# A change to a kernel

A Trainium2 kernel in raw Bass. Each change is traced through the code before it is run; then its result is given, and at the end why.

## The inputs

From the reference program:

~~~python
kernel_name = 'mk_adj_preln_d2_adj_r2_79a6ce'
~~~

The reference program's inputs, by name, type and shape:

~~~text
x: float32 [4096, 128]
adj: float32 [4096, 4096]
L0_gnn_W0: float32 [128, 128]
L0_gnn_b0: float32 [128]
L0_gnn_W1: float32 [128, 128]
L0_gnn_b1: float32 [128]
L1_gnn_W: float32 [128, 128]
L1_gnn_b: float32 [128]
~~~

## The kernel

This version passes the check below. Parts that the changes do not touch are left out, as marked.

~~~python
from contextlib import ExitStack
import concourse.bass as bass
from concourse import mybir
ALU = mybir.AluOpType
ACT = mybir.ActivationFunctionType
AX_X = mybir.AxisListType.X
F32 = mybir.dt.float32
F32R = mybir.dt.float32r
BF16 = mybir.dt.bfloat16
U8 = mybir.dt.uint8
U16 = mybir.dt.uint16
I32 = mybir.dt.int32
P = 128
EPS_LN = 1e-5
TINY = 2.0 ** -100
SAFE_SCORE = 60.0
def build(nc, x, adj, W0, b0, W1, b1, Wg, bg, out):
    N, E = x.shape
    assert E == P
    BW = 512
    NB = N // BW
    NJ = N // P
    UNITS = NJ // 2
    RT = BW // P
    CW = 512
    CPR = N // CW
    CHUNKS = RT * CPR
    PAIRS = 2
    AHEAD = 4
    SCALE = float(E) ** -0.5
    EPI = 5
    assert CHUNKS == 2 * UNITS and UNITS % PAIRS == 0 and NB % 2 == 0
    h1T_dram = nc.dram_tensor("h1T_scratch", [P, N], F32, kind="Internal").ap()
    x1_dram = nc.dram_tensor("x1_scratch", [N, E], F32, kind="Internal").ap()
    with ExitStack() as ctx:
        base = -(-nc.sbuf_base // 32) * 32
        at = {"next": base}
        SIZE = {F32: 4, F32R: 4, BF16: 2, U8: 1, U16: 2, I32: 4}
        def place(name, shape, dt, offset=None):
            n = SIZE[dt]
            for s in shape[1:]:
                n *= s
            n = -(-n // 32) * 32
            if offset is None:
                offset = at["next"]
                at["next"] += n
            return nc.alloc_sbuf_tensor_at(name, list(shape), dt, offset=offset), offset, offset + n
        adjT, adjT_at, _ = place("adjT", [P, NB, NJ, BW], U8)
        high, high_at, _ = place("high", [P, N], F32R)
        low, low_at, _ = place("low", [P, N], F32R)
        feat, feat_at, _ = place("feat", [P, NJ, P], F32)
        chunk, chunk_at, _ = place("chunk", [P, PAIRS, 2, CW], F32)
        prob, prob_at, _ = place("prob", [P, 2, 2, BW], F32)
        psumR, _, _ = place("prob_sum", [P, BW], F32)
        tA, _, _ = place("tA", [P, BW], F32)
        tB, _, _ = place("tB", [P, BW], F32)
        tC, _, _ = place("tC", [P, BW], F32)
        ident, _, _ = place("ident", [P, P], F32)
        ident_bf, _, _ = place("ident_bf", [P, P], BF16)
        WT_high, _, _ = place("WT_high", [P, 2, P], F32R)
        WT_low, _, _ = place("WT_low", [P, 2, P], F32R)
        row_in_block, _, _ = place("row_in_block", [P, BW], U16)
        junk, _, _ = place("junk", [P, 2, CW], U8)
        deg_part, _, _ = place("deg_part", [P, NB * CHUNKS], F32)
        bias_col, _, _ = place("bias_col", [P, 2], F32)
        tiny_sum, _, _ = place("tiny_sum", [P, 2], F32)
        left_in_block, _, _ = place("left_in_block", [P, NB], F32)
        norm_max, _, _ = place("norm_max", [P, NB], F32)
        all_safe, _, _ = place("all_safe", [P, 1], I32)
        largest, _, _ = place("largest", [P, 1], F32)
        WgT, _, _ = place("WgT", [P, P], F32)
        bg_all, _, _ = place("bg_all", [P, P], F32)
        ones, _, work_end = place("ones", [P, P], F32)
        assert work_end <= nc.sbuf_usable_end, work_end - nc.sbuf_usable_end
        scan = prob[:, 0, :, :]
        row_max, max_all = tA, tB
        x_block, _, o = place("x_block", [P, RT, P], F32, offset=chunk_at)
        stats2, _, o = place("stats2", [P, RT, 6], F32, offset=o)
        stats_all, _, o = place("stats_all", [P, NJ, 6], F32, offset=o)
        mean_var2, _, o = place("mean_var2", [P, NJ, 2], F32, offset=o)
        scal2, _, o = place("scal2", [P, 7, NJ], F32, offset=o)
        deg, droot, dinv, var_eps2, std2, row_scale, row_shift = (scal2[:, k, :] for k in range(7))
        assert o <= prob_at
        blk = NJ * BW
        x_in, _, _ = place("x_in", [P, NJ, P], F32, offset=adjT_at + 7 * blk)
        h_in, _, _ = place("h_in", [P, NJ, P], F32, offset=adjT_at + 6 * blk)
        o = adjT_at + 5 * blk
        w_in, _, o = place("w_in", [P, 3, P], F32, offset=o)
        stats, _, o = place("stats", [P, NJ, 6], F32, offset=o)
        mean_var, _, o = place("mean_var", [P, NJ, 2], F32, offset=o)
        var_eps, _, o = place("var_eps", [P, NJ], F32, offset=o)
        std, _, o = place("std", [P, NJ], F32, offset=o)
        rstd, _, o = place("rstd", [P, NJ], F32, offset=o)
        col0, _, o = place("col0", [P, N // P], F32, offset=o)
        col0_set, _, o = place("col0_set", [P, N // P], F32, offset=o)
        col0_sum, _, o = place("col0_sum", [P, 1], F32, offset=o)
        first_row, _, o = place("first_row", [P, NB], I32, offset=o)
        first_row_f, _, o = place("first_row_f", [P, NB], F32, offset=o)
        assert o <= adjT_at + 6 * blk
        o = high_at
        x1, _, o = place("x1", [P, NJ, P], F32, offset=o)
        part, _, o = place("part", [P, 3, NJ, P], BF16, offset=o)
        adj_bf, _, o = place("adj_bf", [P, 2, 2, BW], BF16, offset=o)
        aggT, _, o = place("aggT", [P, BW], F32, offset=o)
        assert o <= chunk_at
        z, _, o = place("z", [P, 2, RT, P], F32, offset=prob_at)
        res, _, o = place("res", [P, 2, RT, P], F32, offset=o)
        assert o <= prob_at + 16 * BW
        def bank(name, shape):
            return ctx.enter_context(nc.psum_tensor(name, shape, F32))
        pS = bank("pS", [P, 2, 2, BW])
        pAcc = bank("pAcc", [P, 2, BW])
        pMisc = bank("pMisc", [P, BW])
        pT = ctx.enter_context(nc.psum_tensor("pT", [P, 4, 2, P], BF16))
        def sem(name):
            return ctx.enter_context(nc.semaphore(name))
# ... lines 117 to 121 left out
        ident_ready = sem("ident_ready")
# ... lines 123 to 127 left out
        chunk_turned, chunk_summed = sem("chunk_turned"), sem("chunk_summed")
# ... lines 129 to 131 left out
        prob_ready = [sem(f"prob_ready{k}") for k in range(2)]
# ... lines 133 to 150 left out
        deg_step, deg_ready = sem("deg_step"), sem("deg_ready")
        var2_ready, std2_ready, scale_step, scale_ready = sem("var2_ready"), sem("std2_ready"), sem("scale_step"), sem("scale_ready")
        x1_loaded = [sem(f"x1_loaded{k}") for k in range(NB)]
        z_made, part0_ready, rest_made, part1_ready, part2_ready = (
            sem("z_made"), sem("part0_ready"), sem("rest_made"), sem("part1_ready"), sem("part2_ready"))
        x1_biased = sem("x1_biased")
        adj_wide, adj_used, agg_kept = sem("adj_wide"), sem("adj_used"), sem("agg_kept")
        res_made, res_ready = sem("res_made"), sem("res_ready")
        res_stored = [sem(f"res_stored{k}") for k in range(2)]
        def is_int(v):
            return isinstance(v, int)
        def wait(eng, s, value):
            if is_int(value):
                if value > 0:
                    eng.wait_ge(s, value)
            else:
                eng.wait_ge(s, value)
# ... lines 168 to 179 left out
        def one_by_one(eng, body):
# ... lines 181 to 183 left out
            body(NB - 1, False)
        def second_attention(eng, plain, guarded):
            eng.wait_ge(range_known, 1)
            safe = eng.value_load(all_safe[0:1, 0:1], min_val=0, max_val=1)
            with eng.If(safe == 1):
                plain()
            with eng.Else():
                guarded()
            eng.end_ifs()
# ... lines 193 to 197 left out
        turned = pT[:, :, :, :].rearrange("p t c i -> p t (c i)")
        def adj_unit(b, u):
            if is_int(b):
                return adjT[:, b, 2 * u:2 * u + 2, :]
            return adjT[:, bass.ds(b, 1), 2 * u:2 * u + 2, :].rearrange("p a t i -> p (a t) i")
        def over_pairs(eng, body):
            for par in range(2):
                body(par, par)
            with eng.Fori(1, NB // 2) as turn:
                for par in range(2):
                    body(turn * 2 + par, par)
        GROUPS = NJ // 4
        LN = 4
        LT = NJ // LN
        def group_bank(grp):
            return pS[:, (grp // 2) % 2, grp % 2, :]
        def feat_bank(L, grp):
            return pAcc[:, grp % 2, :] if L == 0 else group_bank(grp)
        BATCH = ((0, (NB - 1) * RT), ((NB - 1) * RT, NB * RT))
        ctx.enter_context(nc.allow_non_contiguous_dma(reason="one column of adj"))
        block = ctx.enter_context(nc.Block())
        @block.sync
        def _(sp):
            def load_unit(b, u):
                q, it = u // 2, 2 * (u % 2)
                if u >= PAIRS or not is_int(b):
                    wait(sp, chunk_turned, b * UNITS + u - PAIRS + 1)
                    wait(sp, chunk_summed, b * UNITS + u - PAIRS + 1)
                rows = adj[bass.ds(b * BW + it * P, 2 * P), q * CW:(q + 1) * CW]
                sp.dma_start(chunk[:, u % PAIRS, :, :], rows.rearrange("(c p) j -> p c j", p=P))\
                    .then_inc(chunk_loaded[u % PAIRS], 16)
            for u in range(UNITS):
                load_unit(0, u)
            with sp.Fori(1, NB) as b:
                for u in range(UNITS):
                    load_unit(b, u)
            sp.wait_ge(chunk_turned, NB * UNITS)
            sp.wait_ge(chunk_summed, NB * UNITS)
            for grp in range(GROUPS - 1):
                sp.wait_ge(stored, 16 * (grp + 1))
                if grp >= 4:
                    sp.wait_ge(low_ready, GROUPS + grp - 3)
                sp.dma_start(chunk[:, (grp // 2) % 2, grp % 2, :], h1T_dram[:, grp * BW:(grp + 1) * BW])\
                    .then_inc(h1_loaded[grp % 4], 16)
            sp.wait_ge(low_ready, 2 * GROUPS)
            def load_x(b):
                wait(sp, x1_stored, b * 16)
                wait(sp, stats_made, b)
                sp.dma_start(x_block[:, :, :], x[bass.ds(b * BW, BW), :].rearrange("(t p) d -> p t d", p=P))\
                    .then_inc(x_block_loaded, 16)
            def store_x1(b):
                sp.wait_ge(x1_made, b + 1)
                sp.dma_start(x1_dram[bass.ds(b * BW, BW), :].rearrange("(t p) d -> p t d", p=P), x_block[:, :, :])\
                    .then_inc(x1_stored, 16)
            def load_x1(b):
                sp.dma_start(x1[:, RT * b:RT * (b + 1), :],
                             x1_dram[b * BW:(b + 1) * BW, :].rearrange("(t p) d -> p t d", p=P))\
                    .then_inc(x1_loaded[b], 16)
            load_x(0)
            store_x1(0)
            with sp.Fori(1, NB - 1) as b:
                load_x(b)
                store_x1(b)
            load_x(NB - 1)
            sp.wait_ge(own_made[1], NB)
            sp.wait_ge(prob_used[1], NB * UNITS)
            for b in range(NB - 1):
                load_x1(b)
            store_x1(NB - 1)
            sp.wait_ge(x1_stored, 16 * NB)
            load_x1(NB - 1)
            for k in range(2):
                sp.wait_ge(res_stored[k], 16 * (NB // 2))
        @block.gpsimd
        def _(pool):
            nc.gpsimd.memset(ident[:, :], 0.0).then_inc(pool_step, 1)
            nc.gpsimd.memset(ones[:, :], 1.0).then_inc(consts_ready, 1)
            nc.gpsimd.iota(row_in_block[:, :], pattern=[[1, BW]], base=0, channel_multiplier=0).then_inc(consts_ready, 1)
            nc.gpsimd.iota(first_row[:, :], pattern=[[BW, NB]], base=0, channel_multiplier=0).then_inc(consts_ready, 1)
            pool.wait_ge(pool_step, 1)
            nc.gpsimd.affine_select(out=ident[:, :], in_=ident[:, :], compare_op=ALU.not_equal, fill=1.0, base=0,
                                    pattern=[[-1, P]], channel_multiplier=1).then_inc(consts_ready, 1)
            pool.dma_start(col0[:, :], adj[:, 0:1].rearrange("(p t) a -> p (t a)", p=P)).then_inc(col0_loaded, 16)
            def guarded():
                for b in range(NB):
                    wait(pool, shifted, b * UNITS)
                    wait(pool, epi_step[1], b * EPI)
                    pool.wait_ge(row_max_step, (b + 1) * UNITS * 2)
                    nc.gpsimd.partition_all_reduce(max_all[:, :], row_max[:, :], P, bass.bass_isa.ReduceOp.max)\
                        .then_inc(max_spread, 1)
            second_attention(pool, lambda: None, guarded)
            for b in range(NB):
                rows = x1[:, RT * b:RT * (b + 1), :]
                pool.wait_ge(z_made, b + 1)
                nc.gpsimd.tensor_tensor(rows, rows, bg_all[:, :].rearrange("p (a d) -> p a d", a=1).broadcast_to([P, RT, P]),
                                        ALU.add).then_inc(x1_biased, 1)
        @block.scalar
        def _(act):
            x_rows = x.rearrange("(t p) d -> p t d", p=P)
            for part_x in range(LN):
                tiles = slice(LT * part_x, LT * (part_x + 1))
                act.dma_start(x_in[:, tiles, :], x_rows[:, tiles, :]).then_inc(x_loaded[part_x], 16)
            for k, w in enumerate((W0, W1, Wg)):
                act.dma_start(w_in[:, k, :], w).then_inc(w_loaded, 16)
            for k, b in enumerate((b0, b1)):
                act.dma_start(bias_col[:, k:k + 1], b.rearrange("(d a) -> d a", a=1)).then_inc(bias_loaded, 16)
            act.dma_start(bg_all[:, :], bg.rearrange("(a d) -> a d", a=1).broadcast_to([P, P])).then_inc(bias_loaded, 16)
            def keep_unit(b, u):
                act.wait_ge(chunk_turned, b * UNITS + u + 1)
                nc.scalar.activation(kept_place(b, u), turned, ACT.Copy).then_inc(kept_by_act, 1)
            def sum_unit(b, u):
                act.wait_ge(chunk_loaded[u % PAIRS], 16 * (b * (UNITS // PAIRS) + u // PAIRS + 1))
                wait(act, chunk_summed, b * UNITS + u)
                for c in range(2):
                    last = nc.scalar.activation(junk[:, c, :], chunk[:, u % PAIRS, c, :], ACT.Copy,
# ... lines 313 to 358 left out
            def epi_relu(L, b):
                act.wait_ge(epi_step[L], b * EPI + EPI)
                nc.scalar.activation(tC[:, :], tA[:, :], ACT.Relu, bias=bias_col[:, L:L + 1]).then_inc(relu_done[L], 1)
                if L == 0:
                    act.wait_ge(relu_done[L], b + 1)
                    if not (is_int(b) and b == NB - 1):
                        act.dma_start(h1T_dram[:, bass.ds(b * BW, BW)], tC[:, :]).then_inc(stored, 16)
                    nc.scalar.activation(tA[:, :], tC[:, :], ACT.Square).then_inc(square_ready, 1)
            def attention(L):
                def body(b, par, has_prev, has_next):
                    for u in range(UNITS):
                        g = b * UNITS + u
                        act.wait_ge(scores_ready[L], g + 1)
                        if not (is_int(b) and b == 0 and u < 2):
                            wait(act, prob_used[L], g - 1)
                            wait(act, prob_added[L], g - 1)
                        nc.scalar.activation(prob[:, u % 2, :, :], pS[:, u % 2, :, :], ACT.Exp,
                                             scale=SCALE).then_inc(exp_ready[L], 1)
                        ahead = turned_unit(b, u, has_next)
                        if L == 0 and ahead:
                            if u % 2 == 0:
                                keep_unit(*ahead)
                            sum_unit(*ahead)
                        if has_prev and u == 1:
                            epi_own(L, b - 1)
                        if has_prev and u == 9:
                            epi_relu(L, b - 1)
                        if not has_next and u == UNITS - 1:
                            epi_own(L, b)
# ... lines 388 to 409 left out
            feat_copy(1, GROUPS - 1)
            def guarded():
                def body(b, has_next):
                    for u in range(UNITS):
                        act.wait_ge(shifted, b * UNITS + u + 1)
                        nc.scalar.activation(prob[:, u % 2, :, :], prob[:, u % 2, :, :], ACT.Exp,
                                             scale=SCALE).then_inc(exp_ready[1], 1)
                    epi_own(1, b)
                    if has_next:
                        epi_relu(1, b)
                one_by_one(act, body)
            second_attention(act, lambda: attention(1), guarded)
            def roots(batch):
                lo, hi = BATCH[batch]
                act.wait_ge(var2_ready, batch + 1)
                if batch == 0:
                    act.wait_ge(deg_ready, 1)
                    nc.scalar.activation(droot, deg, ACT.Sqrt)
                nc.scalar.activation(std2[:, lo:hi], var_eps2[:, lo:hi], ACT.Sqrt).then_inc(std2_ready, 1)
            def first_part(grp):
                act.wait_ge(x1_loaded[grp], 16)
                act.wait_ge(scale_ready, 1 if grp < NB - 1 else 2)
                if grp >= 2:
                    act.wait_ge(part2_ready, grp - 1)
                for t in range(RT):
                    col = RT * grp + t
                    last = nc.scalar.activation(z[:, grp % 2, t, :], x1[:, col, :], ACT.Relu,
                                                bias=row_shift[:, col:col + 1], scale=row_scale[:, col:col + 1])
                last.then_inc(z_made, 1)
                act.wait_ge(z_made, grp + 1)
                nc.scalar.activation(part[:, 0, RT * grp:RT * (grp + 1), :], z[:, grp % 2, :, :], ACT.Copy)\
                    .then_inc(part0_ready, 1)
            def second_part(grp):
                act.wait_ge(rest_made, grp + 1)
                nc.scalar.activation(part[:, 1, RT * grp:RT * (grp + 1), :], z[:, grp % 2, :, :], ACT.Copy)\
                    .then_inc(part1_ready, 1)
            roots(0)
            act.wait_ge(own_made[1], NB)
            act.wait_ge(prob_used[1], NB * UNITS)
            act.wait_ge(sum_kept[1], NB)
            first_part(0)
            epi_relu(1, NB - 1)
            first_part(1)
            second_part(0)
            roots(1)
            for grp in range(2, NB):
                first_part(grp)
                second_part(grp - 1)
            second_part(NB - 1)
            def body(b, par):
                act.wait_ge(adj_used, (b + 1) * UNITS)
                wait(act, res_made, b)
                nc.scalar.activation(aggT[:, :], pAcc[:, par, :], ACT.Copy).then_inc(agg_kept, 1)
                act.wait_ge(res_ready, b + 1)
                act.dma_start(out[bass.ds(b * BW, BW), :].rearrange("(t p) d -> p t d", p=P),
                              res[:, par, :, :]).then_inc(res_stored[par], 16)
            over_pairs(act, body)
        @block.vector
        def _(dve):
            def keep_unit(b, u):
                dve.wait_ge(chunk_turned, b * UNITS + u + 1)
                nc.vector.tensor_copy(kept_place(b, u), turned).then_inc(kept_by_dve, 1)
            dve.wait_ge(consts_ready, 4)
            nc.vector.tensor_copy(ident_bf[:, :], ident[:, :]).then_inc(ident_ready, 1)
            def x_variances(part_x):
                tiles = range(LT * part_x, LT * (part_x + 1))
                dve.wait_ge(x_loaded[part_x], 16)
                for t in tiles:
                    last = nc.vector.bn_stats(stats[:, t, :], x_in[:, t, :])
                last.then_inc(x_stats, 1)
                dve.wait_ge(x_stats, part_x + 1)
                for t in tiles:
                    last = nc.vector.bn_aggr(mean_var[:, t, :], stats[:, t, :])
                last.then_inc(x_means, 1)
                dve.wait_ge(x_means, part_x + 1)
                sl = slice(tiles[0], tiles[-1] + 1)
                nc.vector.tensor_scalar(var_eps[:, sl], mean_var[:, sl, 1], EPS_LN, None, ALU.add).then_inc(var_ready, 1)
            def x_normal(part_x):
                tiles = range(LT * part_x, LT * (part_x + 1))
# ... lines 489 to 570 left out
            def residual(b):
                dve.wait_ge(turned_back, b + 1)
                dve.wait_ge(x_block_loaded, 16 * (b + 1))
                nc.vector.tensor_tensor(x_block[:, :, :], x_block[:, :, :],
                                        pMisc[:, :].rearrange("p (t d) -> p t d", t=RT), ALU.add).then_inc(x1_made, 1)
            def statistics(b):
                dve.wait_ge(x1_made, b + 1)
                for t in range(RT):
                    last = nc.vector.bn_stats(stats2[:, t, :], x_block[:, t, :])
                last.then_inc(stats_made, 1)
                dve.wait_ge(stats_made, b + 1)
                nc.vector.tensor_copy(stats_all[:, bass.ds(b * RT, RT), :], stats2[:, :, :]).then_inc(stats_kept, 1)
            def means(blocks):
                dve.wait_ge(stats_kept, blocks[-1] + 1)
                for b in blocks:
                    for t in range(RT * b, RT * (b + 1)):
                        last = nc.vector.bn_aggr(mean_var2[:, t, :], stats_all[:, t, :])
                    last.then_inc(mean_var_kept, 1)
            def attention(L):
                def body(b, par, has_prev, has_next):
                    for u in range(UNITS):
                        if L == 0 and u % 2 == 0:
                            dve.wait_ge(kept_by_act, b * (UNITS // 2) + u // 2 + 1)
                            dve.wait_ge(kept_by_dve, b * (UNITS // 2) + u // 2 + 1)
                        g = b * UNITS + u
                        pr = prob[:, u % 2, :, :]
                        a = adj_unit(b, u)
                        dve.wait_ge(exp_ready[L], g + 1)
                        nc.vector.tensor_tensor(pr, pr, a, ALU.mult).then_inc(prob_ready[L], 1)
                        ahead = turned_unit(b, u, has_next)
                        if L == 0 and ahead and u % 2 == 1:
                            keep_unit(*ahead)
                        add_unit(L, b, u)
                        if not has_prev and u == 10:
                            tiny(L)
                        if has_prev and 4 <= u < 4 + EPI:
                            epilogue(L, b - 1, 1 - par, u - 4)
                        if has_prev and u == 12 and L == 0:
                            epi_norm(b - 1)
                        if has_prev and u == 12 and L == 1:
                            residual(b - 1)
                            statistics(b - 1)
                        if L == 1 and not has_next and u in (2, 3):
                            means(range(3 * u - 6, 3 * u - 3))
                        if L == 1 and not has_next and u == 13:
                            means(range(NB - 2, NB - 1))
                    keep_sum(L, b)
# ... lines 618 to 639 left out
                def body(b, has_next):
                    if is_int(b) and b == 0:
                        tiny(1)
                    else:
                        dve.wait_ge(relu_done[1], b)
                        dve.wait_ge(prob_used[1], b * UNITS)
                    for u in range(UNITS):
                        g = b * UNITS + u
                        dve.wait_ge(scan_scores, g + 1)
                        wait(dve, row_max_step, 2 * g)
                        nc.vector.tensor_tensor(scan[:, :, :], pS[:, u % 2, :, :], adj_unit(b, u),
                                                ALU.mult).then_inc(masked, 1)
                        dve.wait_ge(masked, g + 1)
                        if u == 0:
                            wait(dve, max_spread, b)
                            nc.vector.tensor_copy(row_max[:, :], scan[:, 0, :]).then_inc(row_max_step, 1)
                        else:
                            nc.vector.tensor_tensor(row_max[:, :], row_max[:, :], scan[:, 0, :],
                                                    ALU.max).then_inc(row_max_step, 1)
                        dve.wait_ge(row_max_step, 2 * g + 1)
                        nc.vector.tensor_tensor(row_max[:, :], row_max[:, :], scan[:, 1, :],
                                                ALU.max).then_inc(row_max_step, 1)
                        dve.wait_ge(row_max_step, 2 * g + 2)
                    dve.wait_ge(max_spread, b + 1)
                    for u in range(UNITS):
                        g = b * UNITS + u
                        pr = prob[:, u % 2, :, :]
                        dve.wait_ge(scores_ready[1], g + 1)
                        if not (is_int(b) and b == 0 and u < 2):
                            dve.wait_ge(prob_used[1], g - 1)
                            dve.wait_ge(prob_added[1], g - 1)
                        for h in range(2):
                            last = nc.vector.tensor_tensor(pr[:, h, :], pS[:, u % 2, h, :], max_all[:, :],
                                                           ALU.subtract)
                        last.then_inc(shifted, 1)
                        dve.wait_ge(exp_ready[1], g + 1)
                        nc.vector.scalar_tensor_tensor(out=pr, in0=pr, scalar=3e38, in1=adj_unit(b, u),
                                                       op0=ALU.min, op1=ALU.mult).then_inc(prob_ready[1], 1)
                        add_unit(1, b, u)
                    keep_sum(1, b)
                    if has_next:
                        for step in range(EPI):
                            epilogue(1, b, 1, step)
                        residual(b)
                        statistics(b)
                    else:
                        means(range(NB - 1))
# ... lines 687 to 707 left out
            nc.vector.tensor_reduce(deg.rearrange("p (b t) -> p b t", t=RT),
                                    deg_part[:, :].rearrange("p (b q t) -> p b t q", q=CPR, t=RT), AX_X,
                                    ALU.add).then_inc(deg_step, 1)
            dve.wait_ge(deg_step, 1)
            nc.vector.tensor_scalar(deg, deg, 1.0, None, ALU.add).then_inc(deg_ready, 1)
            second_attention(dve, lambda: attention(1), guarded)
            def variances(batch):
                lo, hi = BATCH[batch]
                dve.wait_ge(mean_var_kept, hi // RT)
                nc.vector.tensor_scalar(var_eps2[:, lo:hi], mean_var2[:, lo:hi, 1], EPS_LN, None,
                                        ALU.add).then_inc(var2_ready, 1)
            def scales(batch):
                lo, hi = BATCH[batch]
                dve.wait_ge(std2_ready, batch + 1)
                if batch == 0:
                    nc.vector.reciprocal(dinv, droot).then_inc(deg_step, 1)
                nc.vector.reciprocal(var_eps2[:, lo:hi], std2[:, lo:hi]).then_inc(scale_step, 1)
                dve.wait_ge(deg_step, 2)
                dve.wait_ge(scale_step, 2 * batch + 1)
                nc.vector.tensor_tensor(row_scale[:, lo:hi], var_eps2[:, lo:hi], dinv[:, lo:hi],
                                        ALU.mult).then_inc(scale_step, 1)
                dve.wait_ge(scale_step, 2 * batch + 2)
                nc.vector.scalar_tensor_tensor(out=row_shift[:, lo:hi], in0=mean_var2[:, lo:hi, 0], scalar=-1.0,
                                               in1=row_scale[:, lo:hi], op0=ALU.mult,
                                               op1=ALU.mult).then_inc(scale_ready, 1)
            def other_parts(grp):
                dve.wait_ge(part0_ready, grp + 1)
                tiles = slice(RT * grp, RT * (grp + 1))
                nc.vector.tensor_tensor(z[:, grp % 2, :, :], z[:, grp % 2, :, :], part[:, 0, tiles, :],
                                        ALU.subtract).then_inc(rest_made, 1)
                dve.wait_ge(part1_ready, grp + 1)
                nc.vector.tensor_tensor(part[:, 2, tiles, :], z[:, grp % 2, :, :], part[:, 1, tiles, :],
                                        ALU.subtract).then_inc(part2_ready, 1)
            variances(0)
            scales(0)
            for step in range(EPI):
                epilogue(1, NB - 1, 1, step)
            def body(b, par):
                for u in range(UNITS):
                    g = b * UNITS + u
                    if is_int(b) and b == 0 and u % 2 == 0:
                        other_parts(u // 2)
                    if not (is_int(b) and b == 0 and u < 2):
                        dve.wait_ge(adj_used, g - 1)
                    nc.vector.tensor_copy(adj_bf[:, u % 2, :, :], adj_unit(b, u)).then_inc(adj_wide, 1)
                    if is_int(b) and b == 0 and u == 1:
                        residual(NB - 1)
                        statistics(NB - 1)
                        means(range(NB - 1, NB))
                        variances(1)
                    if is_int(b) and b == 0 and u == 3:
                        scales(1)
                    if u == 2 and not (is_int(b) and b == 0):
                        finish(b - 1, 1 - par)
            def finish(b, par):
                dve.wait_ge(res_made, b + 1)
                dve.wait_ge(x1_biased, NB)
                if not (is_int(b) and b < 2):
                    dve.wait_ge(res_stored[par], (b - par) * 8)
                for t in range(RT):
                    row = b * RT + t
                    last = nc.vector.scalar_tensor_tensor(
                        out=res[:, par, t, :], in0=pMisc[:, t * P:(t + 1) * P], scalar=scal2[:, 2, bass.ds(row, 1)],
                        in1=x1[:, bass.ds(row, 1), :].rearrange("p a d -> p (a d)"), op0=ALU.mult, op1=ALU.add)
                last.then_inc(res_ready, 1)
            over_pairs(dve, body)
            finish(NB - 1, 1)
        @block.tensor
        def _(pe):
            pe.wait_ge(consts_ready, 4)
            def turn_unit(b, u):
# ... lines 779 to 781 left out
                else:
                    wait(pe, kept_by_dve, b * (UNITS // 2) + u // 2)
                for c in range(2):
                    upper = chunk[:, u % PAIRS, c, :].bitcast(BF16).rearrange("p (j two) -> p j two", two=2)[:, :, 1]
# ... lines 786 to 862 left out
            def denominator(L, b):
                pe.wait_ge(own_kept[L], b + 1)
                pe.wait_ge(sum_kept[L], b + 1)
                nc.tensor.matmul(pMisc[:, :], ones[:, :], tA[:, :], start=True, stop=True).then_inc(den_made[L], 1)
# ... lines 867 to 869 left out
            def turn_back(b):
                pe.wait_ge(relu_done[1], b + 1)
                for t in range(RT):
                    mm = nc.tensor.transpose(pMisc[:, t * P:(t + 1) * P], tC[:, t * P:(t + 1) * P], ident[:, :])
                mm.then_inc(turned_back, 1)
# ... lines 875 to 881 left out
                def body(b, par, has_prev, has_next):
                    for u in range(UNITS):
                        ahead = turned_unit(b, u, has_next)
                        if L == 0 and ahead:
                            turn_unit(*ahead)
                        if u < UNITS - 1:
                            scores(L, b, u + 1)
                        elif has_next:
                            scores(L, b + 1, 0)
                        if not has_prev and u == 8:
                            sum_feat(L)
                        if has_prev and u == 1:
                            own(L, b - 1)
                        if has_prev and u == 3:
                            denominator(L, b - 1)
                        if has_prev and u == 11:
                            norms(b - 1) if L == 0 else turn_back(b - 1)
                        if not has_next and u == 14:
                            own(L, b)
                        if u == 0 and not (is_int(b) and b < 2):
                            pe.wait_ge(epi_step[L], (b - 1) * EPI)
                        mix(L, b, par, u)
                scores(L, 0, 0)
                over_blocks(pe, body)
            def guarded():
                def body(b, has_next):
                    if is_int(b) and b == 0:
                        sum_feat(1)
                    for u in range(UNITS):
                        g = b * UNITS + u
                        if u < 2:
                            wait(pe, shifted, b * UNITS)
                        else:
                            pe.wait_ge(row_max_step, 2 * g - 2)
                        unit_scores(b, u).then_inc(scan_scores, 1)
                    pe.wait_ge(max_spread, b + 1)
                    for u in range(UNITS):
                        if u >= 2:
                            pe.wait_ge(shifted, b * UNITS + u - 1)
                        unit_scores(b, u).then_inc(scores_ready[1], 1)
                        if u >= 1:
                            if u == 1:
                                wait(pe, epi_step[1], b * EPI)
                            mix(1, b, 1, u - 1)
                    mix(1, b, 1, UNITS - 1)
                    own(1, b)
                    if has_next:
                        denominator(1, b)
                        turn_back(b)
# ... lines 931 to 939 left out
            pe.wait_ge(norm_read, NB)
            pe.wait_ge(feat_ready, 2 * GROUPS)
            second_attention(pe, lambda: attention(1), guarded)
            denominator(1, NB - 1)
            turn_back(NB - 1)
            def body(b, par):
                for u in range(UNITS):
                    pe.wait_ge(adj_wide, b * UNITS + u + 1)
                    if is_int(b) and b == 0 and u % 2 == 0:
                        pe.wait_ge(part2_ready, u // 2 + 1)
                    if u == 0 and not (is_int(b) and b < 2):
                        pe.wait_ge(agg_kept, b - 1)
                    if u == UNITS - 1:
                        for t in range(RT):
                            for k in range(3):
                                own = part[:, k, bass.ds(b * RT + t, 1), :].rearrange("p a d -> p (a d)")
                                nc.tensor.matmul(pAcc[:, par, t * P:(t + 1) * P], own, ident_bf[:, :], start=False,
                                                 stop=False, skip_group_check=True)
                    for h in range(2):
                        for k in range(3):
                            mm = nc.tensor.matmul(pAcc[:, par, :], part[:, k, 2 * u + h, :], adj_bf[:, u % 2, h, :],
                                                  start=(u == 0 and h == 0 and k == 0),
                                                  stop=(u == UNITS - 1 and h == 1 and k == 2))
                    mm.then_inc(adj_used, 1)
                    if u == 1 and not (is_int(b) and b == 0):
                        project(b - 1)
            def project(b):
                pe.wait_ge(agg_kept, b + 1)
                wait(pe, res_ready, b)
                pe.wait_ge(x1_made, NB)
                for t in range(RT):
                    mm = nc.tensor.matmul(pMisc[:, t * P:(t + 1) * P], aggT[:, t * P:(t + 1) * P], WgT[:, :],
                                          start=True, stop=True)
                mm.then_inc(res_made, 1)
            over_pairs(pe, body)
            project(NB - 1)
_INS = ['x', 'adj', 'L0_gnn_W0', 'L0_gnn_b0', 'L0_gnn_W1', 'L0_gnn_b1', 'L1_gnn_W', 'L1_gnn_b']
_OUTS = [((4096, 128), 'float32')]
def kernel(**inputs):
# ... lines 979 to 984 left out
    for name in _INS:
        a = _np.ascontiguousarray(inputs[name])
        arrays[f"in_{name}_dram"] = a
        args.append(nc.dram_tensor(f"in_{name}_dram", a.shape, _mybir.dt.from_np(a.dtype), kind="ExternalInput").ap())
    for i, (shape, dtype) in enumerate(_OUTS):
        dt = _mybir.dt.from_np(_np.dtype(dtype))
        args.append(nc.dram_tensor(f"out_{i}_dram", shape, dt, kind="ExternalOutput").ap())
# ... lines 992 to 995 left out
~~~

## The check

Each version is built for the chip and then run in the instruction-level simulator with its race detector on. The run must end, and the outputs must be finite and agree with the reference within bounds. A version can fail by a data race, a semaphore race, a deadlock, NaN or inf, wrong values, a read of memory that it has not written, or a refusal by the build. The simulator fills memory that was never written with NaN and refuses most reads of bytes that still belong to an earlier tile.

## Change 1, to the kernel above

~~~diff
--- before.py
+++ after.py
@@ -29,6 +29,7 @@
     AHEAD = 4
     SCALE = float(E) ** -0.5
     EPI = 5
+    SLOTS = 4
     assert CHUNKS == 2 * UNITS and UNITS % PAIRS == 0 and NB % 2 == 0
     h1T_dram = nc.dram_tensor("h1T_scratch", [P, N], F32, kind="Internal").ap()
     x1_dram = nc.dram_tensor("x1_scratch", [N, E], F32, kind="Internal").ap()
@@ -60,7 +61,7 @@
         WT_high, _, _ = place("WT_high", [P, 2, P], F32R)
         WT_low, _, _ = place("WT_low", [P, 2, P], F32R)
         row_in_block, _, _ = place("row_in_block", [P, BW], U16)
-        junk, _, _ = place("junk", [P, 2, CW], U8)
+        junk, junk_at, _ = place("junk", [P, 2, CW], U8)
         deg_part, _, _ = place("deg_part", [P, NB * CHUNKS], F32)
         bias_col, _, _ = place("bias_col", [P, 2], F32)
         tiny_sum, _, _ = place("tiny_sum", [P, 2], F32)
@@ -74,13 +75,16 @@
         assert work_end <= nc.sbuf_usable_end, work_end - nc.sbuf_usable_end
         scan = prob[:, 0, :, :]
         row_max, max_all = tA, tB
+        diag_plus, _, _ = place("diag_plus", [P, RT, P], BF16, offset=junk_at)
         x_block, _, o = place("x_block", [P, RT, P], F32, offset=chunk_at)
         stats2, _, o = place("stats2", [P, RT, 6], F32, offset=o)
         stats_all, _, o = place("stats_all", [P, NJ, 6], F32, offset=o)
         mean_var2, _, o = place("mean_var2", [P, NJ, 2], F32, offset=o)
         scal2, _, o = place("scal2", [P, 7, NJ], F32, offset=o)
         deg, droot, dinv, var_eps2, std2, row_scale, row_shift = (scal2[:, k, :] for k in range(7))
+        res, _, o = place("res", [P, 2, RT, P], F32, offset=o)
         assert o <= prob_at
+        z = res
         blk = NJ * BW
         x_in, _, _ = place("x_in", [P, NJ, P], F32, offset=adjT_at + 7 * blk)
         h_in, _, _ = place("h_in", [P, NJ, P], F32, offset=adjT_at + 6 * blk)
@@ -99,13 +103,12 @@
         assert o <= adjT_at + 6 * blk
         o = high_at
         x1, _, o = place("x1", [P, NJ, P], F32, offset=o)
-        part, _, o = place("part", [P, 3, NJ, P], BF16, offset=o)
-        adj_bf, _, o = place("adj_bf", [P, 2, 2, BW], BF16, offset=o)
-        aggT, _, o = place("aggT", [P, BW], F32, offset=o)
+        z_high, _, o = place("z_high", [P, NJ, P], F32R, offset=o)
+        z_low, _, o = place("z_low", [P, NJ, P], F32R, offset=o)
         assert o <= chunk_at
-        z, _, o = place("z", [P, 2, RT, P], F32, offset=prob_at)
-        res, _, o = place("res", [P, 2, RT, P], F32, offset=o)
+        adj_wide, _, o = place("adj_wide", [P, SLOTS, BW], F32R, offset=prob_at)
         assert o <= prob_at + 16 * BW
+        aggT = psumR
         def bank(name, shape):
             return ctx.enter_context(nc.psum_tensor(name, shape, F32))
         pS = bank("pS", [P, 2, 2, BW])
@@ -151,10 +154,11 @@
         deg_step, deg_ready = sem("deg_step"), sem("deg_ready")
         var2_ready, std2_ready, scale_step, scale_ready = sem("var2_ready"), sem("std2_ready"), sem("scale_step"), sem("scale_ready")
         x1_loaded = [sem(f"x1_loaded{k}") for k in range(NB)]
-        z_made, part0_ready, rest_made, part1_ready, part2_ready = (
-            sem("z_made"), sem("part0_ready"), sem("rest_made"), sem("part1_ready"), sem("part2_ready"))
+        z_made, z_high_ready, z_low_ready = sem("z_made"), sem("z_high_ready"), sem("z_low_ready")
         x1_biased = sem("x1_biased")
-        adj_wide, adj_used, agg_kept = sem("adj_wide"), sem("adj_used"), sem("agg_kept")
+        wide_by_dve, wide_by_act = sem("wide_by_dve"), sem("wide_by_act")
+        diag_step, self_loops = sem("diag_step"), sem("self_loops")
+        adj_used, agg_kept = sem("adj_used"), sem("agg_kept")
         res_made, res_ready = sem("res_made"), sem("res_ready")
         res_stored = [sem(f"res_stored{k}") for k in range(2)]
         def is_int(v):
@@ -200,6 +204,16 @@
             if is_int(b):
                 return adjT[:, b, 2 * u:2 * u + 2, :]
             return adjT[:, bass.ds(b, 1), 2 * u:2 * u + 2, :].rearrange("p a t i -> p (a t) i")
+        def adj_tile(b, t):
+            if is_int(b):
+                return adjT[:, b, t, :]
+            return adjT[:, bass.ds(b, 1), t, :].rearrange("p a i -> p (a i)")
+        def widened_by_act(b, t):
+            return t % 4 == 3 if is_int(b) and b == 0 else t % 2 == 1
+        def widened_before(b, t):
+            if is_int(b) and b == 0:
+                return t // 4, t - t // 4
+            return b * (NJ // 2) - NJ // 4 + t // 2, b * (NJ // 2) + NJ // 4 + (t + 1) // 2
         def over_pairs(eng, body):
             for par in range(2):
                 body(par, par)
@@ -213,6 +227,7 @@
             return pS[:, (grp // 2) % 2, grp % 2, :]
         def feat_bank(L, grp):
             return pAcc[:, grp % 2, :] if L == 0 else group_bank(grp)
+        PROJECT, FINISH = 7, 12
         BATCH = ((0, (NB - 1) * RT), ((NB - 1) * RT, NB * RT))
         ctx.enter_context(nc.allow_non_contiguous_dma(reason="one column of adj"))
         block = ctx.enter_context(nc.Block())
@@ -266,6 +281,11 @@
             store_x1(NB - 1)
             sp.wait_ge(x1_stored, 16 * NB)
             load_x1(NB - 1)
+            def store_result(b, par):
+                sp.wait_ge(res_ready, b + 1)
+                sp.dma_start(out[bass.ds(b * BW, BW), :].rearrange("(t p) d -> p t d", p=P),
+                             res[:, par, :, :]).then_inc(res_stored[par], 16)
+            over_pairs(sp, store_result)
             for k in range(2):
                 sp.wait_ge(res_stored[k], 16 * (NB // 2))
         @block.gpsimd
@@ -278,6 +298,24 @@
             nc.gpsimd.affine_select(out=ident[:, :], in_=ident[:, :], compare_op=ALU.not_equal, fill=1.0, base=0,
                                     pattern=[[-1, P]], channel_multiplier=1).then_inc(consts_ready, 1)
             pool.dma_start(col0[:, :], adj[:, 0:1].rearrange("(p t) a -> p (t a)", p=P)).then_inc(col0_loaded, 16)
+            def add_self_loops(b):
+                pool.wait_ge(prob_ready[1], (b + 1) * UNITS)
+                wait(pool, self_loops, b)
+                diags = [adjT[:, b, b * RT + t, t * P:(t + 1) * P] for t in range(RT)]
+                for t in range(RT):
+                    last = nc.gpsimd.tensor_copy(diag_plus[:, t, :], diags[t])
+                last.then_inc(diag_step, 1)
+                pool.wait_ge(diag_step, 2 * b + 1)
+                nc.gpsimd.tensor_tensor(diag_plus[:, :, :], diag_plus[:, :, :],
+                                        ident_bf[:, :].rearrange("p (a i) -> p a i", a=1).broadcast_to([P, RT, P]),
+                                        ALU.add).then_inc(diag_step, 1)
+                pool.wait_ge(diag_step, 2 * b + 2)
+                for t in range(RT):
+                    last = nc.gpsimd.tensor_copy(diags[t], diag_plus[:, t, :])
+                last.then_inc(self_loops, 1)
+            def plain():
+                for b in range(NB):
+                    add_self_loops(b)
             def guarded():
                 for b in range(NB):
                     wait(pool, shifted, b * UNITS)
@@ -285,7 +323,10 @@
                     pool.wait_ge(row_max_step, (b + 1) * UNITS * 2)
                     nc.gpsimd.partition_all_reduce(max_all[:, :], row_max[:, :], P, bass.bass_isa.ReduceOp.max)\
                         .then_inc(max_spread, 1)
-            second_attention(pool, lambda: None, guarded)
+                    add_self_loops(b)
+            pool.wait_ge(ident_ready, 1)
+            pool.wait_ge(chunk_summed, NB * UNITS)
+            second_attention(pool, plain, guarded)
             for b in range(NB):
                 rows = x1[:, RT * b:RT * (b + 1), :]
                 pool.wait_ge(z_made, b + 1)
@@ -426,44 +467,53 @@
                     act.wait_ge(deg_ready, 1)
                     nc.scalar.activation(droot, deg, ACT.Sqrt)
                 nc.scalar.activation(std2[:, lo:hi], var_eps2[:, lo:hi], ACT.Sqrt).then_inc(std2_ready, 1)
-            def first_part(grp):
+            def rows_and_high(grp):
                 act.wait_ge(x1_loaded[grp], 16)
                 act.wait_ge(scale_ready, 1 if grp < NB - 1 else 2)
                 if grp >= 2:
-                    act.wait_ge(part2_ready, grp - 1)
+                    act.wait_ge(z_low_ready, grp - 1)
                 for t in range(RT):
                     col = RT * grp + t
                     last = nc.scalar.activation(z[:, grp % 2, t, :], x1[:, col, :], ACT.Relu,
                                                 bias=row_shift[:, col:col + 1], scale=row_scale[:, col:col + 1])
                 last.then_inc(z_made, 1)
                 act.wait_ge(z_made, grp + 1)
-                nc.scalar.activation(part[:, 0, RT * grp:RT * (grp + 1), :], z[:, grp % 2, :, :], ACT.Copy)\
-                    .then_inc(part0_ready, 1)
-            def second_part(grp):
-                act.wait_ge(rest_made, grp + 1)
-                nc.scalar.activation(part[:, 1, RT * grp:RT * (grp + 1), :], z[:, grp % 2, :, :], ACT.Copy)\
-                    .then_inc(part1_ready, 1)
+                tiles = slice(RT * grp, RT * (grp + 1))
+                nc.scalar.activation(z_high[:, tiles, :], z[:, grp % 2, :, :], ACT.Copy)\
+                    .then_inc(z_high_ready, 1)
+            def widen(b, t):
+                if t < 2 or is_int(b) and b == 0 and t == 3:
+                    act.wait_ge(self_loops, b + 1)
+                if not (is_int(b) and b == 0 and t < SLOTS):
+                    act.wait_ge(adj_used, b * NJ + t - SLOTS + 1)
+                nc.scalar.activation(adj_wide[:, t % SLOTS, :], adj_tile(b, t), ACT.Copy).then_inc(wide_by_act, 1)
+            def keep_agg(b, par):
+                act.wait_ge(adj_used, (b + 1) * NJ)
+                wait(act, res_made, b)
+                nc.scalar.activation(aggT[:, :], pAcc[:, par, :], ACT.Copy).then_inc(agg_kept, 1)
             roots(0)
             act.wait_ge(own_made[1], NB)
             act.wait_ge(prob_used[1], NB * UNITS)
             act.wait_ge(sum_kept[1], NB)
-            first_part(0)
+            rows_and_high(0)
             epi_relu(1, NB - 1)
-            first_part(1)
-            second_part(0)
+            rows_and_high(1)
+            widen(0, 3)
             roots(1)
-            for grp in range(2, NB):
-                first_part(grp)
-                second_part(grp - 1)
-            second_part(NB - 1)
             def body(b, par):
-                act.wait_ge(adj_used, (b + 1) * UNITS)
-                wait(act, res_made, b)
-                nc.scalar.activation(aggT[:, :], pAcc[:, par, :], ACT.Copy).then_inc(agg_kept, 1)
-                act.wait_ge(res_ready, b + 1)
-                act.dma_start(out[bass.ds(b * BW, BW), :].rearrange("(t p) d -> p t d", p=P),
-                              res[:, par, :, :]).then_inc(res_stored[par], 16)
+                if is_int(b) and b == 0:
+                    for grp in range(2, GROUPS):
+                        rows_and_high(grp)
+                        widen(0, 4 * grp - 1)
+                    widen(0, NJ - 1)
+                    return
+                for t in range(NJ):
+                    if widened_by_act(b, t):
+                        widen(b, t)
+                    if t == 1:
+                        keep_agg(b - 1, 1 - par)
             over_pairs(act, body)
+            keep_agg(NB - 1, 1)
         @block.vector
         def _(dve):
             def keep_unit(b, u):
@@ -730,34 +780,38 @@
                 nc.vector.scalar_tensor_tensor(out=row_shift[:, lo:hi], in0=mean_var2[:, lo:hi, 0], scalar=-1.0,
                                                in1=row_scale[:, lo:hi], op0=ALU.mult,
                                                op1=ALU.mult).then_inc(scale_ready, 1)
-            def other_parts(grp):
-                dve.wait_ge(part0_ready, grp + 1)
+            def low_of_z(grp):
+                dve.wait_ge(z_high_ready, grp + 1)
                 tiles = slice(RT * grp, RT * (grp + 1))
-                nc.vector.tensor_tensor(z[:, grp % 2, :, :], z[:, grp % 2, :, :], part[:, 0, tiles, :],
-                                        ALU.subtract).then_inc(rest_made, 1)
-                dve.wait_ge(part1_ready, grp + 1)
-                nc.vector.tensor_tensor(part[:, 2, tiles, :], z[:, grp % 2, :, :], part[:, 1, tiles, :],
-                                        ALU.subtract).then_inc(part2_ready, 1)
+                nc.vector.tensor_tensor(z_low[:, tiles, :], z[:, grp % 2, :, :],
+                                        z_high[:, tiles, :].bitcast(F32), ALU.subtract).then_inc(z_low_ready, 1)
+            def widen(b, t):
+                if t < 2 or is_int(b) and b == 0 and t == 3:
+                    dve.wait_ge(self_loops, b + 1)
+                if not (is_int(b) and b == 0 and t < SLOTS):
+                    dve.wait_ge(adj_used, b * NJ + t - SLOTS + 1)
+                nc.vector.tensor_copy(adj_wide[:, t % SLOTS, :], adj_tile(b, t)).then_inc(wide_by_dve, 1)
             variances(0)
             scales(0)
             for step in range(EPI):
                 epilogue(1, NB - 1, 1, step)
             def body(b, par):
-                for u in range(UNITS):
-                    g = b * UNITS + u
-                    if is_int(b) and b == 0 and u % 2 == 0:
-                        other_parts(u // 2)
-                    if not (is_int(b) and b == 0 and u < 2):
-                        dve.wait_ge(adj_used, g - 1)
-                    nc.vector.tensor_copy(adj_bf[:, u % 2, :, :], adj_unit(b, u)).then_inc(adj_wide, 1)
-                    if is_int(b) and b == 0 and u == 1:
+                first = is_int(b) and b == 0
+                for t in range(NJ):
+                    if first and t % 4 == 0 and t > 0:
+                        low_of_z(t // 4)
+                    if not widened_by_act(b, t):
+                        widen(b, t)
+                    if first and t == 2:
+                        low_of_z(0)
+                    if first and t == 3:
                         residual(NB - 1)
                         statistics(NB - 1)
                         means(range(NB - 1, NB))
                         variances(1)
-                    if is_int(b) and b == 0 and u == 3:
+                    if first and t == 7:
                         scales(1)
-                    if u == 2 and not (is_int(b) and b == 0):
+                    if t == FINISH and not first:
                         finish(b - 1, 1 - par)
             def finish(b, par):
                 dve.wait_ge(res_made, b + 1)
@@ -943,25 +997,20 @@
             denominator(1, NB - 1)
             turn_back(NB - 1)
             def body(b, par):
-                for u in range(UNITS):
-                    pe.wait_ge(adj_wide, b * UNITS + u + 1)
-                    if is_int(b) and b == 0 and u % 2 == 0:
-                        pe.wait_ge(part2_ready, u // 2 + 1)
-                    if u == 0 and not (is_int(b) and b < 2):
+                for t in range(NJ):
+                    by_act, by_dve = widened_before(b, t)
+                    if widened_by_act(b, t):
+                        pe.wait_ge(wide_by_act, by_act + 1)
+                    else:
+                        pe.wait_ge(wide_by_dve, by_dve + 1)
+                    if is_int(b) and b == 0 and t % 4 == 0:
+                        pe.wait_ge(z_low_ready, t // 4 + 1)
+                    if t == 0 and not (is_int(b) and b < 2):
                         pe.wait_ge(agg_kept, b - 1)
-                    if u == UNITS - 1:
-                        for t in range(RT):
-                            for k in range(3):
-                                own = part[:, k, bass.ds(b * RT + t, 1), :].rearrange("p a d -> p (a d)")
-                                nc.tensor.matmul(pAcc[:, par, t * P:(t + 1) * P], own, ident_bf[:, :], start=False,
-                                                 stop=False, skip_group_check=True)
-                    for h in range(2):
-                        for k in range(3):
-                            mm = nc.tensor.matmul(pAcc[:, par, :], part[:, k, 2 * u + h, :], adj_bf[:, u % 2, h, :],
-                                                  start=(u == 0 and h == 0 and k == 0),
-                                                  stop=(u == UNITS - 1 and h == 1 and k == 2))
-                    mm.then_inc(adj_used, 1)
-                    if u == 1 and not (is_int(b) and b == 0):
+                    nc.tensor.matmul(pAcc[:, par, :], z_high[:, t, :], adj_wide[:, t % SLOTS, :], start=(t == 0), stop=False)
+                    nc.tensor.matmul(pAcc[:, par, :], z_low[:, t, :], adj_wide[:, t % SLOTS, :], start=False,
+                                     stop=(t == NJ - 1)).then_inc(adj_used, 1)
+                    if t == PROJECT and not (is_int(b) and b == 0):
                         project(b - 1)
             def project(b):
                 pe.wait_ge(agg_kept, b + 1)
~~~

### Trace

1. The hunks in order.
 - Constants: `SLOTS = 4`. `diag_plus` [P,4,128] BF16 overlays `junk`.
 - `res` moves behind `scal2` in the chunk region, and `z = res`.
 - `z_high` and `z_low` (F32R) replace `part`; `adj_wide` [P,4,512] F32R lies on `prob`; `aggT = psumR`.
 - Semaphores: the part chain and the old `adj_wide` go. `z_high_ready`, `z_low_ready`, `wide_by_dve`, `wide_by_act`, `diag_step` and `self_loops` come.
 - Helpers: `adj_tile`, `widened_by_act`, `widened_before`.
 - SP takes over the result stores. Pool adds the identity to the diagonals in `adjT`.
 - ACT: `rows_and_high`, `widen`, `keep_agg`. DVE: `low_of_z`, `widen`, and `finish` at t=12. PE: two F32R matmuls per tile, no own-row matmuls, `project` at t=7.

2. Sizes, with NB=8, NJ=32, UNITS=16, RT=4. The chunk region has 8192 bytes. The overlay is 2048+96+768+256+896+4096 = 8160, so `assert o <= prob_at` holds. `high`, `low` and `feat` have 3×16384 = 49152 bytes; `x1`, `z_high` and `z_low` take exactly that, and the assert allows equality. `adj_wide` is 4×512×4 = 8192 = 16*BW. `junk` has 1024 bytes and `diag_plus` needs 1024. No new space is reserved.

3. Can `junk` still be written when Pool uses `diag_plus`? The printed writer is `sum_unit` on ACT in layer 0. Pool executes `pool.wait_ge(chunk_summed, NB * UNITS)`, the same total that SP awaits. `ident_bf` is written by DVE and closed by `ident_ready` 1.

4. Diagonal geometry: `adjT` is indexed [j in tile, i block, j tile, i]. Block b, tile 4b+t, columns 128t to 128t+127 hold j=i exactly where the partition equals the column offset. Adding `ident_bf` gives 0, 1 or 2 for a 0/1 adjacency, exact in BF16 and U8. That replaces the own-row matmuls. The degree comes from `deg_part`, not from `adjT`, so its 1.0 is not added twice.

5. Can attention still read a diagonal when Pool changes it? Block b of layer 1 reads only `adj_unit(b, u)`. The last read is the multiply that increments `prob_ready[1]`, and Pool waits for (b+1)*16. In the guarded path the scan reads of block b precede those multiplies on DVE. That path's Pool order also holds: the all-reduce of b, then the self loops of b. DVE needs only `max_spread` from Pool to produce the awaited count, and never waits on `self_loops` during attention, so no cycle appears.

6. Pool on Pool: the Trainium skill's GPSIMD page says consecutive Pool instructions are no barrier between cores. The code waits on `diag_step` 2b+1 after the four copies, 2b+2 after the add, and `self_loops` b before `diag_plus` is reused. Each core runs its own share of the copies in order, so the increment on the last one covers the earlier three. All operands are in SBUF.

7. Counts of widened tiles. Block 0: ACT takes t=3,7,...,31 (8 tiles), DVE 24. `widened_before(0,4)` gives 1 and 3, correct. Block 1, t=0: 16-8=8 and 16+8=24, correct. Block 1, t=1: ACT 8, DVE 25, correct. Block 7, t=31: ACT 112-8+15=119, so the wait is 120 = 8+7*16. The queues issue in the same ascending order.

8. Slots: tile g uses g%4 and waits `adj_used` ≥ g-3, meaning tile g-4 is consumed. For block 1, t=0, that is 29. PE increments once per tile on the second matmul. The Trainium skill's TensorE page states that matmuls start and complete in program order, so this also covers the first.

9. Self-loop waits: in block 0 DVE waits at t=0 and ACT at t=3; in later blocks DVE waits at t=0 and ACT at t=1, each before its first read of the block. Every later tile on either queue follows those.

10. Is `prob` free when DVE writes `adj_wide` slots 0 to 2? ACT has `prob_used[1]` = 128 and `sum_kept[1]`. DVE has no such printed wait, but first runs `epilogue(1, NB - 1, 1, step)`, whose body is left out. The printed neighbours help: PE issues `denominator(1, NB - 1)` after all mixing, and the epilogue must consume that block's result. The old code at this point wrote `adj_bf` in the tail of `feat`, which the same mix matmuls read, so for those matmuls' reads the ordering needed is the one already required. The final Exp writes are behind `exp_ready`.

11. Are `low` and `feat` free for `z_high` and `z_low`? ACT waits for `own_made[1]` 8 and `prob_used[1]` 128 before `rows_and_high(0)`; DVE inherits that through `z_high_ready`. `z` in the chunk region comes after these too, so the h1 landing reads lie behind the layer 1 features. It does not touch `x_block` or `scal2`.

12. Block 0 for a deadlock. DVE widens 0, 1, 2, then `low_of_z(0)` needs `z_high_ready` 1, given before `epi_relu`. DVE `residual(7)` needs `turned_back` 8, which follows that relu. ACT does `rows_and_high(1)`, `widen(0,3)`, and `roots(1)` waits for `variances(1)`, at DVE t=3. DVE t=4 needs `z_high_ready` 2, already given. ACT group 2 needs `z_low_ready` 1; `widen(0,7)` needs `adj_used` 4, which tiles 0 to 3 supply. DVE t=7 `scales(1)` needs `roots(1)`; t=8 needs `z_high_ready` 3, issued before `widen(0,7)`. Group 7 needs `z_low_ready` 6 (DVE t=20), `scale_ready` 2 and `x1_loaded[7]`; SP has passed the x1 store by then. The chain advances.

13. Later blocks. ACT block 1 after t=1: `keep_agg(0,0)` waits `adj_used` 32 and copies bank `pAcc[:,0]` while PE is on `pAcc[:,1]`. PE block 2, t=0 waits `agg_kept` 1. `project(0)` at t=7 needs `agg_kept` 1 and `x1_made` 8; `finish(0)` at t=12 needs `res_made` 1. `project(1)` in block 2 needs `res_ready` 1, given in block 1. `aggT` is overwritten only after `res_made` b. The tail runs `keep_agg(7,1)`, `project(7)`, `finish(7,1)`. `psumR` has its last old reader behind `sum_kept[1]` 8.

14. `z` against `res`: `finish(0)` waits `res_made` 1, which PE gives in `project(0)` after its wait for `z_low_ready` 8, and `low_of_z(7)` had waited for ACT's last copy. `finish(2)` waits `res_stored[0]` 16 and `finish(3)` waits `res_stored[1]` 16, each one store. SP's final waits of 64 match four stores per slot.

15. Precision and legality: both matmul operands are F32R, `z_high` and `z_low` are written as F32R, and the low part subtracts the rounded high through `bitcast(F32)`. Small integers are exact. Each output is one bank, started at t=0 and stopped at t=31.

16. Weighing: no fault was found. The riskiest new access is DVE's first write of `adj_wide` over `prob`, closed by the last epilogue behind `denominator(1, NB - 1)`, with its wait lines left out. Next is Pool's in-place change of `adjT`, closed by `pool.wait_ge(prob_ready[1], (b + 1) * UNITS)` and `self_loops`. The forecast is that the version passes.

Verdict before the run: it passes the check (chance of passing: 87 in 100).

### Result

The version passed the check.

## Why change 1 passed

A near version was refused by the build:

~~~text
AssertionError: a register-held lhsT / LDWEIGHTS address is not supported with float32r operands
  line 802, in build: @block.tensor
  line 1004, in _: over_pairs(pe, body)
  line 221, in over_pairs: body(turn * 2 + par, par)
  line 989, in body: nc.tensor.matmul(pAcc[:, par, r * P:(r + 1) * P], rows, ident_r[:, :], start=False,
~~~

From that version to this one (the hunks that bear on the fault; 9 others are left out):

~~~diff
--- before.py
+++ after.py
@@ -298,4 +299,22 @@
                                     pattern=[[-1, P]], channel_multiplier=1).then_inc(consts_ready, 1)
             pool.dma_start(col0[:, :], adj[:, 0:1].rearrange("(p t) a -> p (t a)", p=P)).then_inc(col0_loaded, 16)
+            def add_self_loops(b):
+                pool.wait_ge(prob_ready[1], (b + 1) * UNITS)
+                wait(pool, self_loops, b)
+                diags = [adjT[:, b, b * RT + t, t * P:(t + 1) * P] for t in range(RT)]
+                for t in range(RT):
+                    last = nc.gpsimd.tensor_copy(diag_plus[:, t, :], diags[t])
+                last.then_inc(diag_step, 1)
+                pool.wait_ge(diag_step, 2 * b + 1)
+                nc.gpsimd.tensor_tensor(diag_plus[:, :, :], diag_plus[:, :, :],
+                                        ident_bf[:, :].rearrange("p (a i) -> p a i", a=1).broadcast_to([P, RT, P]),
+                                        ALU.add).then_inc(diag_step, 1)
+                pool.wait_ge(diag_step, 2 * b + 2)
+                for t in range(RT):
+                    last = nc.gpsimd.tensor_copy(diags[t], diag_plus[:, t, :])
+                last.then_inc(self_loops, 1)
+            def plain():
+                for b in range(NB):
+                    add_self_loops(b)
             def guarded():
                 for b in range(NB):
@@ -981,12 +1008,4 @@
                     if t == 0 and not (is_int(b) and b < 2):
                         pe.wait_ge(agg_kept, b - 1)
-                    if t == NJ - 1:
-                        if is_int(b) and b == 0:
-                            pe.wait_ge(ident_r_ready, 1)
-                        for r in range(RT):
-                            for z in (z_high, z_low):
-                                rows = z[:, bass.ds(b * RT + r, 1), :].rearrange("p a d -> p (a d)")
-                                nc.tensor.matmul(pAcc[:, par, r * P:(r + 1) * P], rows, ident_r[:, :], start=False,
-                                                 stop=False, skip_group_check=True)
                     nc.tensor.matmul(pAcc[:, par, :], z_high[:, t, :], adj_wide[:, t % SLOTS, :], start=(t == 0), stop=False)
                     nc.tensor.matmul(pAcc[:, par, :], z_low[:, t, :], adj_wide[:, t % SLOTS, :], start=False,
~~~

The place that could most easily break is how a block's own rows enter the sum. `over_pairs` traces blocks 0 and 1 with integers, then `body(turn * 2 + par, par)` with a register-held `b`. The near version took each own row as `rows = z[:, bass.ds(b * RT + r, 1), :]` and passed it as the stationary operand of an F32R matmul against `ident_r`. Inside the loop that address sits in a register. The build stopped there: "a register-held lhsT / LDWEIGHTS address is not supported with float32r operands", through the frame `body(turn * 2 + par, par)`.

This version has no such matmul. The only stationary operands in the aggregation are `z_high[:, t, :]` and `z_low[:, t, :]`, with `t` from the Python `range(NJ)`, so their addresses are fixed also when `b` is a register. The own rows come from `add_self_loops`, which adds `ident_bf` to the diagonals of `adjT`. In the rest of this phase the register-held block index addresses only `adj_tile`, which ACT and DVE read, the operands of `finish` on DVE and the `out` rows in `store_result`; none of these is a stationary operand.

The original kernel had the same `bass.ds(b * RT + t, 1)` address, but `part` is BF16, which the message's rule does not cover. The rule comes from the message.

The trace in hindsight. The forecast was right. Steps 4 to 6 and 9 justify the self-loop route. Step 15 is where the near version's rule belonged: it checks "both matmul operands are F32R" but not whether the stationary address is fixed, and step 4 only notes that the own-row matmuls are replaced. Step 10 rested on the left-out bodies of `epilogue` and `mix`, and step 3 on the partly left-out `sum_unit`. The pass settles, for the path that the check's inputs take, the doubt about `adj_wide` over `prob`, and the order of block 0 in step 12. Whether both branches of `second_attention` ran is not shown; the chip is not run.

To carry over. When a matmul's operands change from BF16 to F32R, check every stationary operand inside a register loop: its address must not depend on the loop register, as `bass.ds(b * RT + r, 1)` did here.
